# A change to a kernel

A Trainium2 kernel in raw Bass. Each change is traced through the code before it is run; then its result is given, and at the end why.

## The inputs

From the reference program:

~~~python
kernel_name = 'mk_gnn_ffn_d1_gnn_r32_d85fd0'
~~~

The reference program's inputs, by name, type and shape:

~~~text
x: float32 [625, 512]
src: int32 [10625]
dst: int32 [10625]
edge_type_8: int32 [10625]
L0_gnn_W_self: float32 [512, 512]
L0_gnn_b_self: float32 [512]
L0_gnn_W_rel: float32 [16, 512, 512]
L0_gnn_b_rel: float32 [16, 512]
L0_ffn_router_w: float32 [16, 512]
L0_ffn_gate_w: float32 [16, 512, 1024]
L0_ffn_up_w: float32 [16, 512, 1024]
L0_ffn_down_w: float32 [16, 1024, 512]
~~~

## The kernel

This version passes the check below. Parts that the changes do not touch are left out, as marked.

~~~python
from contextlib import ExitStack
import concourse.bass as bass
from concourse import mybir
F32 = mybir.dt.float32
F32R = mybir.dt.float32r
F16 = mybir.dt.float16
I32 = mybir.dt.int32
U32 = mybir.dt.uint32
ALU = mybir.AluOpType
ACT = mybir.ActivationFunctionType
AX = mybir.AxisListType
P = 128
N, D = 625, 512
TP, T = 125, 5
KC = D // P
R = 8
E = 10625
EP, EC = 125, 85
WIN = 18
NW = 36
NPAD = NW * WIN
KEYS = R * WIN
PAIR, PAIRS = 2 * TP, 3
ROUND = 3.0 * 2 ** 22
CH = 3
CAP = CH * P
ROUNDS = -(-E // CAP)
EDGES = 87 * P
KEY = 1024
NX, F = 16, 1024
SLOTS = T * P
FC = F // P
MAXOV = (2 * N - NX) // P
TILES = NX + MAXOV
FIXED = 1
AHEAD = 8
GROUPS = NX + FIXED
B_SELF = 32
LN_EPS = 1e-5
def build(nc, x, src, dst, edge_type, w_self, b_self, w_rel, b_rel, router_w, gate_w, up_w, down_w, out):
    ctx = ExitStack()
    with ctx:
        def sb(name, shape, dt, c=ctx):
            return c.enter_context(nc.sbuf_tensor(name, shape, dt))
        def ps(name, shape, dt, c):
            return c.enter_context(nc.psum_tensor(name, shape, dt))
        def sem(name):
            return ctx.enter_context(nc.semaphore(name))
        edges_dram = nc.dram_tensor("edges_dram", [EDGES, 2], F32).ap()
        ln2_dram = nc.dram_tensor("ln2_dram", [N, D], F32).ap()
        y_dram = nc.dram_tensor("y_dram", [TILES * P, D], F32).ap()
        ident = sb("ident", [P, P], F32)
        ident16 = sb("ident16", [P, P], F16)
        ones = sb("ones", [P, P], F32)
        x_sb = sb("x_sb", [TP, T, D], F32)
        agg_whole = sb("agg_whole", [P, T, D], F32)
        agg_sb = agg_whole[0:TP]
        stats = sb("stats", [TP, T, 6], F32)
        meanvar = sb("meanvar", [TP, T, 2], F32)
        rstd = sb("rstd", [TP, T], F32)
        stage_gate = sb("stage_gate", [P, KC, F], F32)
        before = sb("before", [TP, TP], F16)
        ones16 = sb("ones16", [TP, TP], F16)
        slot_iota = sb("slot_iota", [TP, P], F16)
        expert_iota = sb("expert_iota", [TP, NX], F32)
        tile_iota = sb("tile_iota", [1, TILES], F32)
        token_id = sb("token_id", [TP, T], F32)
        router_sb = sb("router_sb", [NX, D], F32)
        chain = {e: sem(f"{e}_chain") for e in ("dve", "act", "pool")}
        consts_ready = sem("consts_ready")
        x_loaded = sem("x_loaded")
        edge_loaded = sem("edge_loaded")
        small_loaded = sem("small_loaded")
        first_w_loaded = sem("first_w_loaded")
        edges_packed, edges_stored = sem("edges_packed"), sem("edges_stored")
        var_ready, root_ready, ln_ready = sem("var_ready"), sem("root_ready"), sem("ln_ready")
        tr_full, tr_hi, tr_lo = sem("tr_full"), sem("tr_hi"), sem("tr_lo")
        count_ready, count_full = sem("count_ready"), sem("count_full")
        zero_ready = sem("zero_ready")
        next_w_loaded = sem("next_w_loaded")
        self_full, self_added = sem("self_full"), sem("self_added")
        win_loaded = [sem(f"win_loaded{i}") for i in range(4)]
        onehot_ready, a_full, a_stored = sem("onehot_ready"), sem("a_full"), sem("a_stored")
        wa_loaded, wb_loaded = sem("wa_loaded"), sem("wb_loaded")
        t_full, wt_hi, wt_lo = sem("t_full"), sem("wt_hi"), sem("wt_lo")
        a_ready, at_ready = sem("a_ready"), sem("at_ready")
        h_full, h_hi, h_lo = sem("h_full"), sem("h_hi"), sem("h_lo")
        deg_full, deg_copied, agg_full = sem("deg_full"), sem("deg_copied"), sem("agg_full")
        agg_added = sem("agg_added")
        round_sems = range(zero_ready.num, agg_added.num + 1)
        assert len(round_sems) == 25
        route_consts = sem("route_consts")
        later_cleared = sem("later_cleared")
        router_full, router_copied = sem("router_full"), sem("router_copied")
        x2_full, x2_copied, logits_full = sem("x2_full"), sem("x2_copied"), sem("logits_full")
        ln2_stored, gap_ready, exp_ready = sem("ln2_stored"), sem("gap_ready"), sem("exp_ready")
        mask_ready, rank_full, places_ready = sem("mask_ready"), sem("rank_full"), sem("places_ready")
        slots_full, slots_ready, list_ready = sem("slots_full"), sem("slots_ready"), sem("list_ready")
        loaded = {k: [sem(f"{k}{i}_loaded") for i in range(2)] for k in "gud"}
        split_seen = sem("split_seen")
        split_hi = {k: sem(f"{k}_hi") for k in "gud"}
        split_lo = {k: sem(f"{k}_lo") for k in "gud"}
        done = {k: sem(f"{k}_done") for k in "gud"}
        ahead_loaded = [sem(f"ahead_loaded{i}") for i in range(2)]
        column_copied, column_waited, tokens_loaded = sem("column_copied"), sem("column_waited"), sem("tokens_loaded")
        xt_full, xt_hi_ready, xt_lo_ready = sem("xt_full"), sem("xt_hi_ready"), sem("xt_lo_ready")
        silu_ready, hid_ready = sem("silu_ready"), sem("hid_ready")
        ht_full, ht_hi_ready, ht_lo_ready = sem("ht_full"), sem("ht_hi_ready"), sem("ht_lo_ready")
        y_copied, y_stored, all_stored = sem("y_copied"), sem("y_stored"), sem("all_stored")
        first_loaded = [sem(f"first_loaded{t}") for t in range(T)]
        second_loaded = [sem(f"second_loaded{t}") for t in range(T)]
        combined, out_stored = sem("combined"), sem("out_stored")
        steps_done = {"dve": 0, "act": 0, "pool": 0}
        def link(name, engine, instruction):
            steps_done[name] += 1
            instruction.then_inc(chain[name], 1)
            engine.wait_ge(chain[name], steps_done[name])
        def normalize(dve, xs, xn, nth, prepare=None):
            v = nc.vector
            for t in range(T + 1):
                if t < T:
                    if prepare:
                        link("dve", dve, prepare(t))
                    link("dve", dve, v.bn_stats(stats[:, t], xs[:, t]))
                    link("dve", dve, v.bn_aggr(meanvar[:, t], stats[:, t]))
                    v.tensor_scalar(rstd[:, t:t + 1], meanvar[:, t, 1:2], LN_EPS, None, ALU.add).then_inc(var_ready, 1)
                if t > 0:
                    dve.wait_ge(root_ready, T * nth + t)
                    link("dve", dve, v.reciprocal(rstd[:, t - 1:t], rstd[:, t - 1:t]))
                    v.tensor_scalar(xn[:, t - 1], xs[:, t - 1], meanvar[:, t - 1, 0:1], rstd[:, t - 1:t],
                                    ALU.subtract, ALU.mult).then_inc(ln_ready, 1)
        def root(act, nth, t):
            act.wait_ge(var_ready, T * nth + t + 1)
            nc.scalar.activation(rstd[:, t:t + 1], rstd[:, t:t + 1], ACT.Sqrt).then_inc(root_ready, 1)
        with ExitStack() as g:
            a16 = sb("a16", [TP, T, R, NPAD], F16, g)
            xt_hi = sb("xt_hi", [P, KC, N], F32R, g)
            xt_lo = sb("xt_lo", [P, KC, N], F32R, g)
            w_nat = sb("w_nat", [P, 2, 4, D], F32, g)
            wt_hi_sb = sb("wt_hi_sb", [P, 2, KC, D], F32R, g)
            wt_lo_sb = sb("wt_lo_sb", [P, 2, KC, D], F32R, g)
            iota_row = sb("iota_row", [P, PAIRS * KEYS], F16, g)
            win_key = sb("win_key", [P, NW], F32, g)
            offs = sb("offs", [1, NW + 1], I32, g)
            bias = sb("bias", [B_SELF + 1, D], F32, g)
            first = sb("first", [P, 1], F32, g)
            def load_first(sp, slot, signal):
                sp.dma_start(w_nat[:, slot], (w_self if slot else w_rel[R]).rearrange("(c p) d -> p c d", p=P)).then_inc(signal, 16)
            with ExitStack() as f:
                xn = sb("xn", [TP, T, D], F32, f)
                iota_i = sb("iota_i", [P, PAIRS * KEYS], I32, f)
                e_src = sb("e_src", [EP, EC], I32, f)
                e_dst = sb("e_dst", [EP, EC + 1], I32, f)
                e_type = sb("e_type", [EP, EC], I32, f)
                e_winf = sb("e_winf", [EP, EC], F32, f)
                e_in = sb("e_in", [EP, EC], F32, f)
                e_pair = sb("e_pair", [EP, EC], F32, f)
                e_key = sb("e_key", [EP, EC], F32, f)
                e_pack = sb("e_pack", [EP, EC, 2], F32, f)
                e_pad = sb("e_pad", [7, 73, 2], F32, f)
                below = sb("below", [EP, NW + 1, EC], F32, f)
                win_f = sb("win_f", [EP, NW + 1], F32, f)
                counts = sb("counts", [EP, NW + 2], F32, f)
                crow = sb("crow", [1, NW + 2], F32, f)
                cdiff = sb("cdiff", [1, NW], F32, f)
                flags = sb("flags", [1, 4], F32, f)
                zero_rows = sb("zero_rows", [P, D], F32, f)
# ... lines 168 to 171 left out
                def token_columns(a, t):
                    return a[:, :, t * TP:(t + 1) * TP]
                def turned(t):
                    return p_t[:, t, 0:KC * TP].rearrange("p (c n) -> p c n", c=KC)
                block = f.enter_context(nc.Block())
                @block.sync
                def _(sp):
                    sp.dma_start(e_src[:], src.rearrange("(p c) -> p c", p=EP)).then_inc(edge_loaded, 16)
                    sp.dma_start(e_type[:], edge_type.rearrange("(p c) -> p c", p=EP)).then_inc(edge_loaded, 16)
                    sp.wait_ge(consts_ready, 1)
                    sp.dma_start(e_dst[0:EP - 1, :], bass.AP(dst.tensor, 0, [[EC, EP - 1], [1, EC + 1]])).then_inc(edge_loaded, 16)
                    sp.dma_start(e_dst[EP - 1:EP, 0:EC], dst[(EP - 1) * EC:E].rearrange("(a b) -> a b", a=1)).then_inc(edge_loaded, 16)
                    sp.dma_start(x_sb[:], x.rearrange("(t p) d -> p t d", p=TP)).then_inc(x_loaded, 16)
                    sp.dma_start(router_sb[:], router_w).then_inc(small_loaded, 16)
                    sp.dma_start(bias[0:2 * R], b_rel).then_inc(small_loaded, 16)
                    sp.dma_start(bias[B_SELF:B_SELF + 1], b_self.rearrange("(a d) -> a d", a=1)).then_inc(small_loaded, 16)
                    load_first(sp, 1, first_w_loaded)
                    load_first(sp, 0, first_w_loaded)
                    sp.wait_ge(edges_packed, 1)
                    sp.wait_ge(consts_ready, 5)
                    sp.dma_start(edges_dram[0:E, :].rearrange("(p c) k -> p (c k)", p=EP),
                                 e_pack[:].rearrange("p c k -> p (c k)")).then_inc(edges_stored, 16)
                    sp.dma_start(edges_dram[E:EDGES, :].rearrange("(p c) k -> p (c k)", p=7),
                                 e_pad[:].rearrange("p c k -> p (c k)")).then_inc(edges_stored, 16)
                    sp.wait_ge(route_consts, 1)
                    sp.dma_start(y_dram[NX * P:TILES * P, :].rearrange("(c p) d -> p c d", p=P),
                                 zero_rows[:].unsqueeze(1).to_broadcast([P, MAXOV, D])).then_inc(later_cleared, 16)
                    for i in range(2):
                        sp.dma_start(stage_gate[:, 2 * i:2 * i + 2], gate_w[0].rearrange("(c p) f -> p c f", p=P)[:, 2 * i:2 * i + 2]
                                     ).then_inc(loaded["g"][i], 16)
                    sp.wait_ge(edges_stored, 32)
                    sp.wait_ge(later_cleared, 16)
                    sp.wait_ge(small_loaded, 48)
                    sp.wait_ge(first_w_loaded, 32)
                @block.gpsimd
                def _(pool):
                    nc.gpsimd.memset(e_dst[:], 1 << 20).then_inc(consts_ready, 1)
                    nc.gpsimd.iota(iota_i[:], [[1, PAIRS * KEYS]], base=0, channel_multiplier=0).then_inc(consts_ready, 1)
                    nc.gpsimd.memset(ones[:], 1.0).then_inc(consts_ready, 1)
                    pool.wait_ge(consts_ready, 3)
                    nc.gpsimd.affine_select(out=ident[:], in_=ones[:], compare_op=ALU.is_equal, fill=0.0, base=0,
                                            pattern=[[-1, P]], channel_multiplier=1).then_inc(consts_ready, 1)
                    nc.gpsimd.memset(e_pad[:], -1.0).then_inc(consts_ready, 1)
                    nc.gpsimd.memset(zero_rows[:], 0.0).then_inc(route_consts, 1)
                    nc.gpsimd.memset(agg_sb[:], 0.0)
                    nc.gpsimd.memset(first[:], 1.0)
                    nc.gpsimd.affine_select(out=before[:], in_=ones[0:TP, 0:TP], compare_op=ALU.is_gt, fill=0.0, base=0,
                                            pattern=[[1, TP]], channel_multiplier=-1)
                    nc.gpsimd.tensor_copy(ones16[:], ones[0:TP, 0:TP])
                    nc.gpsimd.iota(token_id_i[:], [[TP, T]], base=0, channel_multiplier=1)
                    link("pool", pool, nc.gpsimd.iota(expert_iota_i[:], [[1, NX]], base=0, channel_multiplier=0))
                    nc.gpsimd.tensor_copy(token_id[:], token_id_i[:])
                    nc.gpsimd.tensor_copy(expert_iota[:], expert_iota_i[:])
                    pool.wait_ge(consts_ready, 5)
                    nc.gpsimd.tensor_copy(slot_iota[:], iota_i[0:TP, 0:P])
                    nc.gpsimd.tensor_copy(tile_iota[:], iota_i[0:1, 0:TILES])
                @block.vector
                def _(dve):
                    v = nc.vector
                    dve.wait_ge(edge_loaded, 64)
                    dve.wait_ge(consts_ready, 2)
                    link("dve", dve, v.tensor_scalar(e_winf[:], e_dst[:, 0:EC], (WIN - 1) / 2, 1 / WIN, ALU.subtract, ALU.mult))
                    link("dve", dve, v.tensor_scalar(e_winf[:], e_winf[:], ROUND, None, ALU.add))
                    v.tensor_scalar(e_winf[:], e_winf[:], ROUND, None, ALU.subtract)
                    v.tensor_scalar(e_pair[:], e_src[:], float(PAIR), None, ALU.is_ge)
                    v.tensor_copy(iota_row[:], iota_i[:])
                    v.tensor_scalar(win_key[:], iota_i[:, 0:NW], float(KEY), None, ALU.mult)
                    link("dve", dve, v.tensor_tensor(below[:, 0, :], e_dst[:, 0:EC], e_dst[:, 1:EC + 1], ALU.is_gt))
                    v.scalar_tensor_tensor(e_in[:], e_winf[:], -float(WIN), e_dst[:, 0:EC], ALU.mult, ALU.add)
                    link("dve", dve, v.scalar_tensor_tensor(e_pair[:], e_src[:], 2.0 * PAIR, e_pair[:], ALU.is_ge, ALU.add))
                    v.tensor_copy(win_f[:], iota_i[0:EP, 0:NW + 1])
                    v.tensor_reduce(counts[:, NW + 1:NW + 2], below[:, 0, :], AX.X, ALU.add)
                    v.scalar_tensor_tensor(e_pack[:, :, 1], e_pair[:], -float(PAIR), e_src[:], ALU.mult, ALU.add)
                    link("dve", dve, v.scalar_tensor_tensor(e_key[:], e_type[:], float(WIN), e_in[:], ALU.mult, ALU.add))
                    link("dve", dve, v.scalar_tensor_tensor(e_key[:], e_pair[:], float(KEYS), e_key[:], ALU.mult, ALU.add))
                    v.scalar_tensor_tensor(e_pack[:, :, 0], e_winf[:], float(KEY), e_key[:], ALU.mult, ALU.add).then_inc(edges_packed, 1)
                    link("dve", dve, v.tensor_tensor(below[:], e_winf[:].unsqueeze(1).to_broadcast([EP, NW + 1, EC]),
                                                    win_f[:].unsqueeze(2).to_broadcast([EP, NW + 1, EC]), ALU.is_lt))
                    v.tensor_reduce(counts[:, 0:NW + 1], below[:], AX.X, ALU.add).then_inc(count_ready, 1)
                    dve.wait_ge(x_loaded, 16)
                    normalize(dve, x_sb, xn, 0)
                    dve.wait_ge(count_full, 1)
                    link("dve", dve, v.tensor_copy(crow[:], p_count[0:1, 0:NW + 2]))
                    link("dve", dve, v.tensor_tensor(cdiff[:], crow[:, 1:NW + 1], crow[:, 0:NW], ALU.subtract))
                    link("dve", dve, v.tensor_reduce(flags[:, 0:1], cdiff[:], AX.X, ALU.max))
                    link("dve", dve, v.tensor_scalar(flags[:, 1:2], flags[:, 0:1], float(CAP), None, ALU.is_gt))
                    link("dve", dve, v.tensor_tensor(flags[:, 2:3], flags[:, 1:2], crow[:, NW + 1:NW + 2], ALU.add))
                    link("dve", dve, v.tensor_scalar(flags[:, 3:4], flags[:, 2:3], 0.0, None, ALU.is_equal))
                    v.tensor_scalar(offs[:, 0:NW], crow[:, 0:NW], flags[:, 3:4], None, ALU.mult)
                    v.tensor_scalar(offs[:, NW:NW + 1], flags[:, 3:4], float(1 - ROUNDS), float(ROUNDS), ALU.mult, ALU.add)
                    for t in range(T):
                        dve.wait_ge(tr_hi, t + 1)
                        v.tensor_tensor(token_columns(xt_lo, t), turned(t), token_columns(xt_hi, t).bitcast(F32),
                                        ALU.subtract)
                @block.scalar
                def _(act):
                    s = nc.scalar
                    for t in range(T):
                        root(act, 0, t)
                    act.wait_ge(consts_ready, 4)
                    s.copy(ident16[:], ident[:])
                    for t in range(T):
                        act.wait_ge(tr_full, t + 1)
                        s.copy(token_columns(xt_hi, t), turned(t)).then_inc(tr_hi, 1)
                @block.tensor
                def _(pe):
                    m = nc.tensor
                    pe.wait_ge(count_ready, 1)
                    pe.wait_ge(consts_ready, 4)
                    m.matmul(p_count[0:1, 0:NW + 2], ones[0:EP, 0:1], counts[:], start=True, stop=True).then_inc(count_full, 1)
                    for t in range(T):
                        pe.wait_ge(ln_ready, t + 1)
                        for dc in range(KC):
                            i = m.transpose(p_t[:, t, dc * TP:(dc + 1) * TP], xn[:, t, dc * P:(dc + 1) * P], ident[0:TP, 0:TP])
                        i.then_inc(tr_full, 1)
            with ExitStack() as f:
                win_edges = sb("win_edges", [P, 4, CH, 2], F32, f)
# ... lines 289 to 303 left out
                with nc.Fori(0, rounds):
                    with nc.Block() as block:
                        @block.sync
                        def _(sp):
                            def w_load(slot, m, signal):
                                sp.dma_start(w_nat[:, slot], w_rel[m].rearrange("(c p) d -> p c d", p=P)
                                             if isinstance(m, int) else
                                             w_rel[bass.ds(m, 1)].rearrange("a (c p) d -> p (a c) d", p=P)).then_inc(signal, 16)
                            def window(q, k):
                                at = sp.value_load(offs[0:1, bass.ds(4 * q + k, 1)], min_val=0, max_val=EDGES - CAP)
                                sp.dma_start(win_edges[:, k], edges_dram[bass.ds(at, CAP), :].rearrange("(p c) k -> p c k", c=CH)
                                             ).then_inc(win_loaded[k], 16)
                            for k in range(4):
                                window(0, k)
                            sp.wait_ge(t_full, KC)
                            w_load(1, 0, wb_loaded)
                            with sp.Fori(1, NW // 4) as q:
                                for k in range(4):
                                    sp.wait_ge(onehot_ready, 4 * q + k - 3)
                                    window(q, k)
                            with sp.Fori(0, R - 1) as r:
                                sp.wait_ge(t_full, 13 * r + 8)
                                w_load(0, r + R + 1, wa_loaded)
                                sp.wait_ge(t_full, 13 * r + 15)
                                w_load(1, r + 1, wb_loaded)
                            sp.wait_ge(t_full, 13 * (R - 1) + 8)
                            load_first(sp, 0, next_w_loaded)
                            sp.wait_ge(t_full, 13 * (R - 1) + 15)
                            load_first(sp, 1, next_w_loaded)
                            sp.wait_ge(next_w_loaded, 32)
                        @block.vector
                        def _(dve):
                            v = nc.vector
                            v.memset(zero_row[:].bitcast(F32), 0.0).then_inc(zero_ready, 1)
                            def window(q, k):
                                dve.wait_ge(win_loaded[k], 16 * q + 16)
                                if not (isinstance(q, int) and q == 0 and k < 2):
                                    dve.wait_ge(a_full, 4 * q + k - 1)
                                for c in range(CH):
                                    v.tensor_scalar(key_hot[:, k % 2, c], iota_row[:], win_key[:, bass.ds(4 * q + k, 1)],
                                                    win_edges[:, k, c, 0:1], ALU.add, ALU.is_equal)
                                for c in range(CH):
                                    i = v.tensor_scalar(src_hot[:, k % 2, c], iota_row[:, 0:PAIR], win_edges[:, k, c, 1:2], None, ALU.is_equal)
                                i.then_inc(onehot_ready, 1)
                            def w_low(slot, dc, hi, bank=p_tr[:]):
                                dve.wait_ge(wt_hi, hi)
                                v.tensor_tensor(wt_lo_sb[:, slot, dc], bank, wt_hi_sb[:, slot, dc].bitcast(F32),
                                                ALU.subtract).then_inc(wt_lo, 1)
                            def h_low(n, hi):
                                dve.wait_ge(h_hi, hi)
                                v.tensor_tensor(h_lo_sb[:, n % 2], p_h[0:TP, n % 2], h_hi_sb[:, n % 2].bitcast(F32),
                                                ALU.subtract).then_inc(h_lo, 1)
                            for dc in range(KC):
                                w_low(1, dc, dc + 1, p_first[dc])
                            for q in range(T + 1):
                                for k in range(4):
                                    window(q, k)
                                    if q > 0 and k == 1:
                                        dve.wait_ge(self_full, q)
                                        v.scalar_tensor_tensor(agg_sb[:, q - 1], p_h[0:TP, (q - 1) % 2], first[0:TP], agg_sb[:, q - 1],
                                                               ALU.mult, ALU.add).then_inc(self_added, 1)
                                    if q == T and k >= 2:
                                        for dc in (2 * k - 4, 2 * k - 3):
                                            w_low(0, dc, KC + dc + 1, p_first[dc])
                            with dve.Fori(T + 1, NW // 4) as q:
                                for k in range(4):
                                    window(q, k)
                            h_low(0, 1)
                            v.tensor_scalar(offs[:, 0:NW], offs[:, 0:NW], float(CAP), None, ALU.add)
                            def steps(r, last):
                                for n in range(2 * T):
                                    if n < 2 * T - 1 or not last:
                                        h_low(n + 1, 10 * r + n + 2)
                                    if n < KC:
                                        w_low(1, n, 8 * r + 8 + n + 1)
                                    if n >= T and n < T + KC and not last:
                                        w_low(0, n - T, 8 * r + 12 + n - T + 1)
                            with dve.Fori(0, R - 1) as r:
                                steps(r, False)
                            steps(R - 1, True)
                            dve.wait_ge(deg_full, 1)
                            v.tensor_copy(degree_t[:, 0:4 * TP], p_tr[0:2 * R, 0:4 * TP])
                            v.tensor_copy(degree_t[:, 4 * TP:N], p_h[0:2 * R, 0, 0:TP]).then_inc(deg_copied, 1)
                            for t in range(T):
                                dve.wait_ge(agg_full, t + 1)
                                v.tensor_tensor(agg_sb[:, t], agg_sb[:, t], p_agg[0:TP, t], ALU.add).then_inc(agg_added, 1)
                            v.memset(first[:], 0.0)
                        @block.scalar
                        def _(act):
                            s = nc.scalar
                            def w_high(slot, dc, full, bank=p_tr[:]):
                                act.wait_ge(t_full, full)
                                s.copy(wt_hi_sb[:, slot, dc], bank).then_inc(wt_hi, 1)
                            def h_high(n, full):
                                act.wait_ge(h_full, full)
                                s.copy(h_hi_sb[:, n % 2], p_h[0:TP, n % 2]).then_inc(h_hi, 1)
                            def a_direct(r, st):
                                s.activation(lhs_a[:, st], a16[:, st, r, 0:N] if isinstance(r, int) else a16[:, st, bass.ds(r, 1), 0:N].rearrange("p a n -> p (a n)"),
                                             ACT.Copy, accum_out=degree[:, st, bass.ds(r, 1)]).then_inc(a_ready, 1)
                            def a_turned(r, dt, full):
                                act.wait_ge(t_full, full)
                                s.activation(lhs_at[:, dt].rearrange("p (t n) -> p t n", t=T), p_tr16[:, :, 0:TP], ACT.Copy,
                                             accum_out=degree[:, dt, bass.ds(r + R, 1)]).then_inc(at_ready, 1)
                            def store_counts(q, k):
                                act.wait_ge(a_full, 4 * q + k + 1)
                                for x in range(2):
                                    tiles = (T + 1 - x) // 2
                                    i = s.copy(a16[:, x::2, :, bass.ds((4 * q + k) * WIN, WIN)],
                                               p_agg[0:TP, 2 * (k % 2) + x, 0:tiles * KEYS].rearrange("p (t r d) -> p t r d", t=tiles, r=R))
                                i.then_inc(a_stored, 1)
                            for dc in range(KC):
                                w_high(1, dc, dc + 1, p_first[dc])
                            with act.Fori(0, T) as q:
                                for k in range(4):
                                    store_counts(q, k)
                            for k in range(4):
                                store_counts(T, k)
                                if k < 2:
                                    for dc in (2 * k, 2 * k + 1):
                                        w_high(0, dc, KC + dc + 1, p_first[dc])
                            h_high(0, 1)
                            with act.Fori(T + 1, NW // 4) as q:
                                for k in range(4):
                                    store_counts(q, k)
                            act.wait_ge(a_stored, NW)
                            for st in range(T):
                                a_direct(0, st)
                            def steps(r, last):
                                base = 13 * r + 8
                                g = 0
                                for n in range(2 * T):
                                    if n < 2 * T - 1 or not last:
                                        h_high(n + 1, 10 * r + n + 2)
                                    if n < KC:
                                        g += 1
                                        w_high(1, n, base + g)
                                    if n < T:
                                        g += 1
                                        a_turned(r, n, base + g)
                                    if n >= T and not last:
                                        if n < T + KC:
                                            g += 1
                                            w_high(0, n - T, base + g)
                                        a_direct(r + 1, n - T)
                            with act.Fori(0, R - 1) as r:
                                steps(r, False)
                            steps(R - 1, True)
                        @block.tensor
                        def _(pe):
# ... lines 453 to 463 left out
                            def split_product(o, slot, t, dc, start, stop):
                                at = slice(t * TP, (t + 1) * TP)
                                m.matmul(o, xt_hi[:, dc, at], wt_hi_sb[:, slot, dc], start=start, stop=False)
                                m.matmul(o, xt_hi[:, dc, at], wt_lo_sb[:, slot, dc], start=False, stop=False)
                                return m.matmul(o, xt_lo[:, dc, at], wt_hi_sb[:, slot, dc], start=False, stop=stop)
                            def h_product(n):
                                for dc in range(KC):
# ... lines 471 to 566 left out
        with ExitStack() as g:
# ... lines 568 to 583 left out
            ahead = [a.rearrange("p (c f) -> p c f", f=F)
                     for a in (agg_whole[:].rearrange("p t d -> p (t d)")[:, 0:2 * F], gate_ahead[:])]
            router_t = sb("router_t", [P, KC, NX], F32, g)
            logits = sb("logits", [TP, T, NX], F32, g)
            rest = sb("rest", [TP, T, NX], F32, g)
            cand = sb("cand", [TP, T, NX], F32, g)
            hot = sb("hot", [TP, 2, T, NX], F32, g)
            mask = sb("mask", [TP, T + 1, NX], F16, g)
            xt2 = hid[:, 0:2 * KC * TP].rearrange("p (b c n) -> p b c n", b=2, c=KC)
            slot_hot = silu[0:TP].bitcast(F16)[:, 0:2 * T * P].rearrange("p (c n) -> p c n", c=2 * T)
# ... lines 594 to 616 left out
            later_tiles = sb("later_tiles", [1, 1], I32, g)
            xn2 = agg_sb
            def w_piece(k, e, i):
                w = w_dram[k][e] if isinstance(e, int) else w_dram[k][bass.ds(e, 1)].rearrange("a r f -> (a r) f")
                rows = w.shape[0] // 2
                return w[i * rows:(i + 1) * rows, :].rearrange("(c p) f -> p c f", p=P)
            def half(ap, k, i):
                c = shape[k][1] // 2
                return ap[:, i * c:(i + 1) * c]
            def is_ahead(k, e):
                return k == "g" and isinstance(e, int) and e == AHEAD
            def staged(k, e, i):
                return ahead[i] if is_ahead(k, e) else half(stage[k], k, i)
            def as_down(ap):
                return ap.rearrange("p c f -> p (c f)").rearrange("p (c f) -> p c f", f=D)
            with ExitStack() as f:
                p_gate = ps("p_gate", [P, F], F32, f)
# ... lines 634 to 637 left out
                p_t = [p_gate[:, 0:KC * TP], p_gate[:, 512:512 + KC * TP]]
                p_router = p_y[:, 0:KC * NX].rearrange("p (c e) -> p c e", c=KC)
                p_logits = p_up[0:TP, 0:T * NX].rearrange("p (t e) -> p t e", t=T)
                p_rank = p_ht[0:TP, 0:(T + 1) * NX].rearrange("p (t e) -> p t e", t=T + 1)
# ... lines 642 to 644 left out
                def _(sp):
                    def load(k, e, i):
                        sp.dma_start(half(stage[k], k, i), w_piece(k, e, i)).then_inc(loaded[k][i], 16)
                    load("u", 0, 0)
                    load("u", 0, 1)
                    load("d", 0, 0)
                    load("d", 0, 1)
                    sp.wait_ge(ln_ready, 2 * T)
                    sp.dma_start(ln2_dram.rearrange("(t p) d -> p t d", p=TP), xn2[:]).then_inc(ln2_stored, 16)
                    def reload(k, e, expert):
                        for i in range(2):
                            sp.wait_ge(split_lo[k], 2 * e - 1 + i)
                            load(k, expert, i)
                    def listed(e):
                        return sp.value_load(tile_expert[0:1, bass.ds(e, 1)], min_val=0, max_val=NX - 1)
                    for k in "gud":
                        reload(k, 1, 1)
                    sp.wait_ge(list_ready, 1)
                    n = sp.value_load(later_tiles[:], min_val=0, max_val=MAXOV) + NX
                    def reload_or_keep(k, e):
                        expert, kept = listed(e), sp.value_load(tile_kept[0:1, bass.ds(e, 1)], min_val=0, max_val=1)
                        for i in range(2):
                            sp.wait_ge(split_lo[k], 2 * e - 1 + i)
                            sp.sem_inc(split_seen, 1)
                            with sp.If(kept < 1):
                                load(k, expert, i)
                            with sp.If(kept > 0):
                                sp.sem_inc(loaded[k][i], 16)
                    for e in (2, 3):
                        reload_or_keep("g", e)
                        reload_or_keep("u", e)
                    def next_tiles(e):
                        reload_or_keep("d", e)
                        reload_or_keep("g", e + 2)
                        reload_or_keep("u", e + 2)
                    expert = listed(AHEAD)
                    sp.wait_ge(ln2_stored, 16)
                    sp.wait_ge(x2_full, T)
                    for i in range(2):
                        sp.dma_start(ahead[i], w_piece("g", expert, i)).then_inc(ahead_loaded[i], 16)
                    with sp.Fori(2, AHEAD - 2) as e:
                        next_tiles(e)
                    reload_or_keep("d", AHEAD - 2)
                    reload_or_keep("u", AHEAD)
                    reload_or_keep("d", AHEAD - 1)
                    expert = listed(AHEAD + 1)
                    for i in range(2):
                        sp.wait_ge(split_lo["g"], 2 * (AHEAD - 1) + i + 1)
                        load("g", expert, i)
                    reload_or_keep("u", AHEAD + 1)
                    with sp.Fori(AHEAD, n - 2) as e:
                        next_tiles(e)
                    reload_or_keep("d", n - 2)
                    last = listed(n - 1)
                    for i in range(2):
                        sp.wait_ge(split_lo["g"], 2 * n - 1 + i)
                        sp.dma_start(as_down(half(stage["g"], "g", i)), w_piece("d", last, i)).then_inc(loaded["g"][i], 16)
                @block.gpsimd
                def _(pool):
                    q = nc.gpsimd
                    def gather(e, at):
                        q.tensor_copy(column[:], slot_token[:, bass.ds(at, 1)]).then_inc(column_copied, 1)
                        pool.wait_ge(column_copied, e + 1)
                        pool.sem_inc(column_waited, 1)
                        q.indirect_dma_start(tokens[:], None, ln2_dram, bass.IndirectOffsetOnAxis(ap=column[:].bitcast(U32), axis=0)
                                             ).then_inc(tokens_loaded, 16)
                    pool.wait_ge(ln2_stored, 16)
                    pool.wait_ge(slots_ready, 1)
                    gather(0, 0)
                    pool.wait_ge(xt_full, 1)
                    gather(1, 1)
                    pool.wait_ge(list_ready, 1)
                    n = pool.value_load(later_tiles[:], min_val=0, max_val=MAXOV) + NX
                    with pool.Fori(2, n) as e:
                        pool.wait_ge(xt_full, e)
                        gather(e, pool.value_load(tile_column[0:1, bass.ds(e, 1)], min_val=0, max_val=T * NX - 1))
                @block.vector
                def _(dve):
                    v = nc.vector
                    def add_relu(t):
                        return v.scalar_tensor_tensor(x_sb[:, t], agg_sb[:, t], 0.0, x_sb[:, t], ALU.max, ALU.add)
                    dve.wait_ge(router_full, 1)
                    v.tensor_copy(router_t[:], p_router).then_inc(router_copied, 1)
                    v.memset(mask[:, T], 0.0)
                    normalize(dve, x_sb, xn2, 1, add_relu)
                    def low(k, e, i):
                        dve.wait_ge(split_hi[k], 2 * e + i + 1)
                        v.tensor_tensor(half(w_lo[k][:], k, i), staged(k, e, i), half(w_hi[k][:], k, i).bitcast(F32),
                                        ALU.subtract).then_inc(split_lo[k], 1)
                    def x_low(e):
                        dve.wait_ge(xt_hi_ready, e + 1)
                        v.tensor_tensor(xs_lo[:].rearrange("p c n -> p (c n)"), p_x[:], xs_hi[:].rearrange("p c n -> p (c n)").bitcast(F32),
                                        ALU.subtract).then_inc(xt_lo_ready, 1)
                    def hidden(e):
                        dve.wait_ge(done["u"], e + 1)
                        for i in range(2):
                            dve.wait_ge(silu_ready, 2 * e + i + 1)
                            v.tensor_tensor(hid[:, i * 512:(i + 1) * 512], silu[:, i * 512:(i + 1) * 512], p_up[:, i * 512:(i + 1) * 512],
                                            ALU.mult).then_inc(hid_ready, 1)
                    def h_low(e):
                        for i in range(2):
                            dve.wait_ge(ht_hi_ready, 2 * e + i + 1)
                            v.tensor_tensor(hs_lo[:, 4 * i:4 * i + 4].rearrange("p c n -> p (c n)"), p_ht[:, i * 512:(i + 1) * 512],
                                            hs_hi[:, 4 * i:4 * i + 4].rearrange("p c n -> p (c n)").bitcast(F32),
                                            ALU.subtract).then_inc(ht_lo_ready, 1)
                    low("g", 0, 0)
                    low("g", 0, 1)
                    dve.wait_ge(logits_full, T)
                    link("dve", dve, v.tensor_copy(logits[:], p_logits))
                    iota = expert_iota[:].unsqueeze(1).to_broadcast([TP, T, NX])
                    def wide(a):
                        return a.unsqueeze(2).to_broadcast([TP, T, NX])
                    for c in range(2):
                        src_logits = logits if c == 0 else rest
                        link("dve", dve, v.tensor_reduce(best[:, c], src_logits[:], AX.X, ALU.max))
                        link("dve", dve, v.tensor_tensor(cand[:], src_logits[:], wide(best[:, c]), ALU.not_equal))
                        link("dve", dve, v.scalar_tensor_tensor(cand[:], cand[:], float(NX), iota, ALU.mult, ALU.add))
                        link("dve", dve, v.tensor_reduce(choice[:, c], cand[:], AX.X, ALU.min))
                        link("dve", dve, v.tensor_tensor(hot[:, c], iota, wide(choice[:, c]), ALU.is_equal))
                        if c == 0:
                            link("dve", dve, v.scalar_tensor_tensor(rest[:], hot[:, 0], -3.0e38, logits[:], ALU.mult, ALU.add))
                    v.tensor_tensor(mask[:, 0:T], hot[:, 0], hot[:, 1], ALU.add).then_inc(mask_ready, 1)
                    v.tensor_tensor(gap[:], best[:, 1], best[:, 0], ALU.subtract).then_inc(gap_ready, 1)
                    for c in range(2):
                        v.tensor_tensor(named[:, c], hot[:, c], wide(token_id[:]), ALU.mult)
                    dve.wait_ge(rank_full, 1)
                    link("dve", dve, v.tensor_copy(rank[:], p_rank))
                    for c in range(2):
                        i = v.tensor_tensor(picked[:, c], hot[:, c], rank[:, 0:T], ALU.mult)
                    link("dve", dve, i)
                    link("dve", dve, v.tensor_reduce(place[:], picked[:], AX.X, ALU.add))
                    link("dve", dve, v.tensor_scalar(nth_tile[:], place[:], float(P), None, ALU.is_ge))
                    for k in range(2, T):
                        link("dve", dve, v.scalar_tensor_tensor(nth_tile[:], place[:], float(k * P), nth_tile[:], ALU.is_ge, ALU.add))
                    link("dve", dve, v.scalar_tensor_tensor(step[:], nth_tile[:], -float(P), place[:], ALU.mult, ALU.add))
                    nths, names = nth_tile[:].rearrange("p c t -> p (c t)"), named[:].rearrange("p c t e -> p (c t) e")
                    steps = step[:].rearrange("p c t -> p (c t)")
                    for c in range(2 * T):
                        v.tensor_scalar(slot_hot[:, c], slot_iota[:], steps[:, c:c + 1], None, ALU.is_equal)
                    for j in range(T):
                        i = v.scalar_tensor_tensor(tag[:, :, j], nths.unsqueeze(2).to_broadcast([TP, 2 * T, NX]), float(j), names,
                                                   ALU.is_equal, ALU.mult)
                    i.then_inc(places_ready, 1)
                    low("u", 0, 0)
# ... lines 789 to 792 left out
                    v.memset(in_group[:, 0:FIXED], 1.0)
                    link("dve", dve, v.tensor_scalar(n_extra, n_tok, float(P), None, ALU.is_gt))
                    for k in range(2, T):
                        link("dve", dve, v.scalar_tensor_tensor(n_extra, n_tok, float(k * P), n_extra, ALU.is_gt, ALU.add))
                    v.tensor_scalar(in_group[:, FIXED:NX], n_extra[:, FIXED:NX], 1.0, None, ALU.add)
                    link("dve", dve, v.tensor_copy(in_group[:, NX:GROUPS], n_extra[:, 0:FIXED]))
                    link("dve", dve, v.tensor_copy(cum[:, 0], in_group[:]))
# ... lines 800 to 805 left out
                    ends = end[0:1].unsqueeze(1).to_broadcast([1, TILES, GROUPS])
                    nth = tile_iota[:].unsqueeze(2).to_broadcast([1, TILES, GROUPS])
                    group, begin, within, beyond = [list_f[:, k] for k in range(4)]
                    v.tensor_tensor(start, end, in_group[:], ALU.subtract)
                    link("dve", dve, v.tensor_tensor(le[:, 0], ends, nth, ALU.is_le))
                    link("dve", dve, v.tensor_tensor(le[:, 1], le[:, 0], ends, ALU.mult))
                    v.tensor_reduce(group, le[:, 0], AX.X, ALU.add)
                    link("dve", dve, v.tensor_reduce(begin, le[:, 1], AX.X, ALU.max))
                    v.tensor_scalar(beyond, group, float(NX), None, ALU.is_ge)
                    link("dve", dve, v.tensor_tensor(within, tile_iota[:], begin, ALU.subtract))
                    v.tensor_scalar(tile_kept[:], within, 0.0, None, ALU.is_gt)
                    link("dve", dve, v.scalar_tensor_tensor(group, beyond, -float(NX), group, ALU.mult, ALU.add))
                    link("dve", dve, v.tensor_tensor(within, within, beyond, ALU.add))
                    link("dve", dve, v.tensor_scalar(within, within, float(T - 1), None, ALU.min))
                    v.tensor_copy(tile_expert[:], group)
                    v.scalar_tensor_tensor(tile_column[:], within, float(NX), group, ALU.mult, ALU.add)
                    v.tensor_scalar(later_tiles[:], end[0:1, GROUPS - 1:GROUPS], float(NX), None, ALU.subtract).then_inc(list_ready, 1)
                    dve.wait_ge(list_ready, 1)
                    low("d", 0, 1)
# ... lines 825 to 828 left out
                    def down_inputs(e):
                        h_low(e)
                        low("d", e, 0)
                        low("d", e, 1)
                    def body(e, nth):
                        if nth == 1:
                            h_low(0)
                        else:
# ... lines 837 to 846 left out
                    dve.wait_ge(exp_ready, 1)
                    link("dve", dve, v.tensor_scalar(best[:, 0], gap[:], 1.0, None, ALU.add))
                    link("dve", dve, v.reciprocal(weight[:, 0], best[:, 0]))
                    v.tensor_tensor(weight[:, 1], weight[:, 0], gap[:], ALU.mult)
                    v.memset(moved[:, FIXED:NX], 0.0)
                    link("dve", dve, v.scalar_tensor_tensor(moved[:, 0:FIXED], start[:, NX:GROUPS], -1.0, start[:, 0:FIXED], ALU.add, ALU.subtract))
                    for table, into in ((start[:, 0:NX], later), (moved[:], moved_by)):
                        for c in range(2):
                            i = v.tensor_tensor(picked[:, c], hot[:, c], table.unsqueeze(1).to_broadcast([TP, T, NX]), ALU.mult)
                        link("dve", dve, i)
                        link("dve", dve, v.tensor_reduce(into[:], picked[:], AX.X, ALU.add))
                    link("dve", dve, v.scalar_tensor_tensor(moved_by[:], nth_tile[:], 0.0, moved_by[:], ALU.is_gt, ALU.mult))
                    link("dve", dve, v.tensor_tensor(later[:], later[:], nth_tile[:], ALU.add))
                    link("dve", dve, v.tensor_tensor(later[:], later[:], moved_by[:], ALU.add))
                    v.scalar_tensor_tensor(y_at[:].rearrange("p (c t) -> p c t", c=2), later[:], float(P), step[:], ALU.mult, ALU.add)
                    body(1, 1)
                    with dve.Fori(2, AHEAD - 1) as e:
                        body(e, None)
                    body(AHEAD - 1, None)
                    with dve.Fori(AHEAD, n - 1) as e:
                        body(e, None)
                    down_inputs(n - 2)
                    low("g", n, 0)
# ... lines 870 to 873 left out
                def _(act):
# ... lines 875 to 924 left out
                    def next_inputs(e, past=False):
# ... lines 926 to 932 left out
                        high("u", e, 1)
                    def body(e, nth, past=False):
                        h_high(e - 1)
                        if nth != 1:
                            y_copy(e - 2, nth == 2)
                            high("d", e - 1, 0)
                            high("d", e - 1, 1)
                        next_inputs(e + 1, past)
# ... lines 941 to 945 left out
                    with act.Fori(3, AHEAD - 1) as e:
                        body(e, None)
                    body(AHEAD - 1, None)
                    with act.Fori(AHEAD, n - 1) as e:
# ... lines 950 to 963 left out
                def _(pe):
                    m = nc.tensor
                    for dc in range(KC):
                        i = m.transpose(p_router[:, dc], router_sb[:, dc * P:(dc + 1) * P], ident[0:NX, 0:NX])
                    i.then_inc(router_full, 1)
                    pe.wait_ge(router_copied, 1)
                    def token_logits(t):
                        pe.wait_ge(x2_copied, t + 1)
# ... lines 972 to 974 left out
                    for t in range(T):
                        pe.wait_ge(ln_ready, T + t + 1)
                        for dc in range(KC):
                            i = m.transpose(p_t[t % 2][:, dc * TP:(dc + 1) * TP], xn2[:, t, dc * P:(dc + 1) * P], ident[0:TP, 0:TP])
# ... lines 979 to 1012 left out
                    def down(e, first, last=False):
# ... lines 1014 to 1024 left out
                        i.then_inc(done["d"], 1)
                    def body(e, nth, last):
                        if nth != 0:
                            turn_hidden(e - 1)
# ... lines 1029 to 1046 left out
            with ExitStack() as f:
# ... lines 1048 to 1051 left out
                def _(pool):
                    for t in range(T):
                        for c, signal in enumerate((first_loaded, second_loaded)):
                            nc.gpsimd.indirect_dma_start(rows[c][:, t], None, y_dram,
                                                         bass.IndirectOffsetOnAxis(ap=y_at[:, c * T + t:c * T + t + 1].bitcast(U32), axis=0)
                                                         ).then_inc(signal[t], 16)
                @block.vector
                def _(dve):
                    v = nc.vector
                    for t in range(T):
                        dve.wait_ge(first_loaded[t], 16)
                        link("dve", dve, v.scalar_tensor_tensor(x_sb[:, t], rows[0][:, t], weight[:, 0, t:t + 1], x_sb[:, t], ALU.mult, ALU.add))
                        dve.wait_ge(second_loaded[t], 16)
                        v.scalar_tensor_tensor(x_sb[:, t], rows[1][:, t], weight[:, 1, t:t + 1], x_sb[:, t], ALU.mult, ALU.add).then_inc(combined, 1)
                @block.sync
                def _(sp):
                    for t in range(T):
                        sp.wait_ge(combined, t + 1)
                        sp.dma_start(out[t * TP:(t + 1) * TP, :], x_sb[:, t]).then_inc(out_stored, 16)
                    sp.wait_ge(out_stored, 16 * T)
NAMES = ["x", "src", "dst", "edge_type_8", "L0_gnn_W_self", "L0_gnn_b_self", "L0_gnn_W_rel", "L0_gnn_b_rel",
         "L0_ffn_router_w", "L0_ffn_gate_w", "L0_ffn_up_w", "L0_ffn_down_w"]
def kernel(**inputs):
# ... lines 1075 to 1079 left out
    args = [nc.dram_tensor(n, a.shape, mybir.dt.from_np(a.dtype), kind="ExternalInput").ap() for n, a in arrays.items()]
    out = nc.dram_tensor("out", (N, D), F32, kind="ExternalOutput").ap()
# ... lines 1082 to 1085 left out
~~~

## The check

Each version is built for the chip and then run in the instruction-level simulator with its race detector on. The run must end, and the outputs must be finite and agree with the reference within bounds. A version can fail by a data race, a semaphore race, a deadlock, NaN or inf, wrong values, a read of memory that it has not written, or a refusal by the build. The simulator fills memory that was never written with NaN and refuses most reads of bytes that still belong to an earlier tile.

## Change 1, to the kernel above

~~~diff
--- before.py
+++ after.py
@@ -115,20 +115,22 @@
             steps_done[name] += 1
             instruction.then_inc(chain[name], 1)
             engine.wait_ge(chain[name], steps_done[name])
-        def normalize(dve, xs, xn, nth, prepare=None):
+        def variances(dve, xs, tiles):
             v = nc.vector
-            for t in range(T + 1):
-                if t < T:
-                    if prepare:
-                        link("dve", dve, prepare(t))
-                    link("dve", dve, v.bn_stats(stats[:, t], xs[:, t]))
-                    link("dve", dve, v.bn_aggr(meanvar[:, t], stats[:, t]))
-                    v.tensor_scalar(rstd[:, t:t + 1], meanvar[:, t, 1:2], LN_EPS, None, ALU.add).then_inc(var_ready, 1)
-                if t > 0:
-                    dve.wait_ge(root_ready, T * nth + t)
-                    link("dve", dve, v.reciprocal(rstd[:, t - 1:t], rstd[:, t - 1:t]))
-                    v.tensor_scalar(xn[:, t - 1], xs[:, t - 1], meanvar[:, t - 1, 0:1], rstd[:, t - 1:t],
-                                    ALU.subtract, ALU.mult).then_inc(ln_ready, 1)
+            for t in tiles:
+                i = v.bn_stats(stats[:, t], xs[:, t])
+            link("dve", dve, i)
+            for t in tiles:
+                i = v.bn_aggr(meanvar[:, t], stats[:, t])
+            link("dve", dve, i)
+            for t in tiles:
+                v.tensor_scalar(rstd[:, t:t + 1], meanvar[:, t, 1:2], LN_EPS, None, ALU.add).then_inc(var_ready, 1)
+        def normalize(dve, xs, xn, nth, t):
+            v = nc.vector
+            dve.wait_ge(root_ready, T * nth + t + 1)
+            link("dve", dve, v.reciprocal(rstd[:, t:t + 1], rstd[:, t:t + 1]))
+            v.tensor_scalar(xn[:, t], xs[:, t], meanvar[:, t, 0:1], rstd[:, t:t + 1],
+                            ALU.subtract, ALU.mult).then_inc(ln_ready, 1)
         def root(act, nth, t):
             act.wait_ge(var_ready, T * nth + t + 1)
             nc.scalar.activation(rstd[:, t:t + 1], rstd[:, t:t + 1], ACT.Sqrt).then_inc(root_ready, 1)
@@ -249,7 +251,9 @@
                                                     win_f[:].unsqueeze(2).to_broadcast([EP, NW + 1, EC]), ALU.is_lt))
                     v.tensor_reduce(counts[:, 0:NW + 1], below[:], AX.X, ALU.add).then_inc(count_ready, 1)
                     dve.wait_ge(x_loaded, 16)
-                    normalize(dve, x_sb, xn, 0)
+                    variances(dve, x_sb, range(T))
+                    for t in range(T):
+                        normalize(dve, x_sb, xn, 0, t)
                     dve.wait_ge(count_full, 1)
                     link("dve", dve, v.tensor_copy(crow[:], p_count[0:1, 0:NW + 2]))
                     link("dve", dve, v.tensor_tensor(cdiff[:], crow[:, 1:NW + 1], crow[:, 0:NW], ALU.subtract))
@@ -721,12 +725,12 @@
                 @block.vector
                 def _(dve):
                     v = nc.vector
-                    def add_relu(t):
-                        return v.scalar_tensor_tensor(x_sb[:, t], agg_sb[:, t], 0.0, x_sb[:, t], ALU.max, ALU.add)
-                    dve.wait_ge(router_full, 1)
-                    v.tensor_copy(router_t[:], p_router).then_inc(router_copied, 1)
-                    v.memset(mask[:, T], 0.0)
-                    normalize(dve, x_sb, xn2, 1, add_relu)
+                    for t in range(T + 1):
+                        if t < T:
+                            link("dve", dve, v.scalar_tensor_tensor(x_sb[:, t], agg_sb[:, t], 0.0, x_sb[:, t], ALU.max, ALU.add))
+                            variances(dve, x_sb, [t])
+                        if t > 0:
+                            normalize(dve, x_sb, xn2, 1, t - 1)
                     def low(k, e, i):
                         dve.wait_ge(split_hi[k], 2 * e + i + 1)
                         v.tensor_tensor(half(w_lo[k][:], k, i), staged(k, e, i), half(w_hi[k][:], k, i).bitcast(F32),
~~~

### Trace

1. Hunks in order.
- Hunk 1 replaces the old `normalize(dve, xs, xn, nth, prepare=None)` by `variances(dve, xs, tiles)` and a per-tile `normalize(dve, xs, xn, nth, t)`. Buffers: `stats`, `meanvar`, `rstd`, `xn`. Semaphores: `var_ready`, `root_ready`, `ln_ready`, the `dve` chain.
- Hunk 2, first block's vector queue: `variances(dve, x_sb, range(T))`, then five `normalize` calls.
- Hunk 3, second phase's vector queue: a loop over `T + 1` with the relu-add, `variances(dve, x_sb, [t])` and `normalize(..., t - 1)`. It deletes `dve.wait_ge(router_full, 1)`, the copy of `p_router` into `router_t` with `.then_inc(router_copied, 1)`, and `v.memset(mask[:, T], 0.0)`.

2. Hunk 1, `variances` with tiles 0..4. Five `bn_stats` write `stats[:, 0]` to `stats[:, 4]`, and only the last gets `link`. Does the wait on the last cover the first four? The Trainium skill's tensor engine page says the VectorE queue is strict FIFO, and in this kernel the earlier statement group `i = v.tensor_tensor(picked[:, c], ...)` followed by `link("dve", dve, i)` relies on the same engine order. The five writes touch disjoint columns, so nothing between them depends on a neighbour. The wait then stands in front of the first `bn_aggr`. The second group is treated alike: five `bn_aggr` write `meanvar[:, 0..4]`, one link, then five adds read `meanvar[:, t, 1:2]`. Each dependent pair has a completion wait between its stages, with the last writer as its signal.

3. Counts for hunk 2. `var_ready` is raised once per tile, 1..5. `root(act, 0, t)` waits for t + 1, so tile 0 is served at 1 and tile 4 at 5. `root_ready` goes 1..5. The new `normalize` waits for `T * nth + t + 1`: 1 for t = 0, 3 for t = 2, 5 for t = 4. The old form waited for `T * nth + t` while handling tile t - 1, which is the same number.

4. Could the square root of tile 0 overlap a DVE write to `rstd`? While ACT works on `rstd[:, 0:1]`, DVE writes `rstd[:, 1:2]` onward, other bytes. DVE returns to column 0 only in `v.reciprocal(rstd[:, t:t + 1], ...)`, behind `dve.wait_ge(root_ready, 1)`. The reciprocal is linked before the `tensor_scalar` that reads it as a pointer scalar, the case where the Trainium skill's VectorE page measures stale reads without a wait. Here the link supplies it. `meanvar[:, t, 0:1]` was already covered by the link on `bn_aggr`.

5. `ln_ready` in the first block reaches 1..5, and PE's `pe.wait_ge(ln_ready, t + 1)` matches. No cycle arises from batching: ACT's roots need only `var_ready`, and all five increments come before DVE's first wait on `root_ready`. `count_ready` is raised earlier on the DVE queue, so PE's count matmul does not depend on this code.

6. Hunk 3's loop, by hand. t = 0: relu-add on `x_sb[:, 0]`, linked, then stats, aggr and the add, `var_ready` = 6. t = 1: the same for tile 1, `var_ready` = 7, then `normalize(..., 1, 0)` waits for `root_ready` >= 6. Middle, t = 3: `var_ready` = 9, normalize tile 2 waits for 8. Last, t = 5: only normalize of tile 4, waits for 10, and `ln_ready` reaches 10. The write `xn2[:, t]` lands in `agg_sb[:, t]`, which the relu-add of that tile read behind a link. The loop itself preserves the old order and values.

7. The deleted lines of hunk 3. Which waits go with the removed increment? The PE queue of this phase has
`i.then_inc(router_full, 1)` and next `pe.wait_ge(router_copied, 1)`. The only printed increment of `router_copied` was `v.tensor_copy(router_t[:], p_router).then_inc(router_copied, 1)`, now gone. Does the new code put it back elsewhere? The three hunks are the whole diff; none adds a `router_copied` increment. In the passing program DVE supplied it, and the second phase's ACT lines are partly left out, so an extra increment there cannot be read; the printed lines show none.

8. Following the wait. PE transposes the four chunks of `router_sb`, raises `router_full` to 1, and then sits at `router_copied` >= 1 with the semaphore at 0. Everything after it in PE program order is never issued: the transposes of `xn2` and the logits matmuls. DVE passes the ten normalization steps, since these need only ACT's roots. It then reaches `low("g", 0, 0)` and `low("g", 0, 1)`, which need `split_hi`, and then `dve.wait_ge(logits_full, T)`. The logits come from PE matmuls, through `p_logits`, so this wait stays short. SP gets to `sp.wait_ge(x2_full, T)` or earlier to `list_ready`, which DVE raises after the logits. POOL waits for `slots_ready`. All queues stand still.

9. Two further losses from the same deletion. `router_t` is allocated by `sb("router_t", [P, KC, NX], F32, g)` and now has no printed writer, so the logits product would take memory without its router weights. `mask[:, T]` has lost its memset; `mask[:, 0:T]` is still written by the `hot` sum, while `p_rank` has T + 1 groups. Both reads belong to PE, behind the wait of step 8, so neither is reached.

10. Does any race precede the stop? Dropping the read of `p_router` removes a PSUM reader and adds none. The arithmetic of steps 2 to 6 is ordered by links and by `root_ready`. Nothing from hunks 1 and 2 fails earlier.

11. Weighing. The reordered normalization holds. The lost increment of `router_copied` stops PE on every schedule, ahead of the unwritten `router_t` and `mask[:, T]`. The forecast is a hang in the second phase, with PE on `router_copied` and DVE on `logits_full` at the latest.

Verdict before the run: it deadlocks (chance of passing: 2 in 100).

### Result

The version deadlocked.

~~~text
DeadlockException: Deadlock detected!
simulate(): machine quiescent with 29 timeline(s) still parked — deadlock:
  core 0 I-2552: parked on SemWait { wait: SyncWait { sync_type: semaphore, id: 112, ant_name: Some("ln_ready"), wait_mode: sem_ge_imm, wait_value: Some(10), wait_reg: None }, receive_overhead_ns: 0 }
  core 0 I-3505: parked on SemWait { wait: SyncWait { sync_type: semaphore, id: 150, ant_name: Some("ln2_stored"), wait_mode: sem_ge_imm, wait_value: Some(16), wait_reg: None }, receive_overhead_ns: 8 }
  core 0 I-3603: parked on SemWait { wait: SyncWait { sync_type: semaphore, id: 111, ant_name: Some("root_ready"), wait_mode: sem_ge_imm, wait_value: Some(8), wait_reg: None }, receive_overhead_ns: 7 }
[cut]
~~~

## Trying a fix

Step 7 found it: no printed line raises `router_copied`. The cut message shows the followers: SP on `ln_ready` 10, DVE on `root_ready` 8, so tile 2's root is missing, likely because ACT waits for PE among its left-out lines. Step 9's two lost writes need restoring too.

~~~diff
--- before.py
+++ after.py
@@ -726,4 +726,7 @@
                 def _(dve):
                     v = nc.vector
+                    dve.wait_ge(router_full, 1)
+                    v.tensor_copy(router_t[:], p_router).then_inc(router_copied, 1)
+                    v.memset(mask[:, T], 0.0)
                     for t in range(T + 1):
                         if t < T:
~~~

The copy raises `router_copied` to 1 before the DVE's first tile, so PE can go on to the `xn2` transposes and ACT can reach tile 2's root. `router_t` and `mask[:, T]` are written again. The split into `variances` and `normalize` stays, with the old counts 6 to 10. The remaining risk is the first block, where one link covers five `bn_stats` or five `bn_aggr`; other groups in the passing kernel do the same. Chance of passing: 94 in 100.

The patched version passed the check.

The run confirms that the three restored lines clear the deadlock; it does not test each alone, and the patched version was not run on a chip. The patch cures the fault and keeps both new helpers. It gives up starting tile 0's relu-add before `router_full`; by the printed lines they could also stand after tile 0's `variances`, which was not run. The forecast's "ACT can reach tile 2's root" is a guess at left-out lines.

## Why change 1 failed

Each wait needs its increment. The rule comes from the code: PE's `pe.wait_ge(router_copied, 1)` stands ahead of its `xn2` transposes. Before the change, the DVE's copy of `p_router` supplied that increment ahead of the normalization. A chip would hang too (not run): the Trainium skill's page on debugging hangs names unsatisfiable semaphore waits as a cause.

The trace in hindsight. Step 7 decided it.

Step 8 is false in three places. "DVE passes the ten normalization steps": this phase has five, and DVE stopped at tile 2, so it reached neither `low("g", 0, 0)` nor `logits_full`. "SP gets to `sp.wait_ge(x2_full, T)` or earlier to `list_ready`": SP is parked before both, on `ln_ready`. "POOL waits for `slots_ready`": its first wait, on `ln2_stored`, holds it.

Step 6's "`ln_ready` reaches 10" does not happen in the failing version.

Step 8's claim that the steps "need only ACT's roots" left out what ACT waits for between roots, which is in unprinted lines. The deadlock and the pass together settle that no left-out line raises `router_copied` in time.

To carry over. When a change rewrites a loop and drops lines beside it, look up each removed `then_inc` among the other queues' waits, then follow the stopped queue's consumers to see which engine stalls first.
